# A change to a kernel

A Trainium2 kernel in raw Bass. Each change is traced through the code before it is run; then its result is given, and at the end why.

## The inputs

From the reference program:

~~~python
kernel_name = 'mk_sandwich_d1_jaxref_r8_5bbef2'
~~~

The reference program's inputs, by name, type and shape:

~~~text
L0_attn_hidden_states: float32 [1, 1024, 512]
L0_attn_in_proj_w: float32 [18560, 512]
L0_attn_conv_w: float32 [10240, 1, 4]
L0_attn_conv_b: float32 [10240]
L0_attn_dt_bias: float32 [128]
L0_attn_A_log: float32 [128]
L0_attn_D: float32 [128]
L0_attn_norm_weight: float32 [8192]
L0_attn_out_proj_w: float32 [512, 8192]
L0_ffn_W_gate: float32 [1376, 512]
L0_ffn_W_up: float32 [1376, 512]
L0_ffn_W_down: float32 [512, 1376]
~~~

## The kernel

This version passes the check below. Parts that the changes do not touch are left out, as marked.

~~~python
from contextlib import ExitStack
import concourse.bass as bass
from concourse import mybir
F32 = mybir.dt.float32
F32R = mybir.dt.float32r
BF16 = mybir.dt.bfloat16
ALU = mybir.AluOpType
ACT = mybir.ActivationFunctionType
P = 128
L = 1024
NC = L // P
HID = 512
KC = HID // P
HEADS = 128
HD = 64
G = 8
# ... lines 17 to 21 left out
BANK = 512
# ... lines 23 to 27 left out
def wait(eng, sem, value):
    if isinstance(value, int) and value <= 0:
        return
    eng.wait_ge(sem, value)
def project(pe, out, w_hi, w_lo, x_hi, x_lo, cols):
    for kc in range(KC):
        w = slice(kc * P, (kc + 1) * P)
        pe.matmul(out, w_hi[:, w], x_hi[:, kc, cols], start=(kc == 0), stop=False)
        pe.matmul(out, w_hi[:, w], x_lo[:, kc, cols], start=False, stop=False)
        last = pe.matmul(out, w_lo[:, w], x_hi[:, kc, cols], start=False, stop=(kc == KC - 1))
# ... lines 38 to 42 left out
def build(nc, x, w_bcdt, w_main, w_ffn, w_down, bc_par, conv_par, norm_w, dt_bias, a_log,
          ident_c, tri_c, after_c, ones_c, rows_c, out):
    ctx = ExitStack()
    with ctx:
        def sb(name, shape, dt, stack=ctx):
            return stack.enter_context(nc.sbuf_tensor(name, shape, dt))
        bcg_dram = nc.dram_tensor("bcg_scratch", (NC, P, G, 3, P), F32, kind="Internal").ap()
        acs_dram = nc.dram_tensor("acs_scratch", (G, G, 3, 2, L), BF16, kind="Internal").ap()
        dts_dram = nc.dram_tensor("dts_scratch", (G, P, 3, NC, 16), F32, kind="Internal").ap()
        psum = ctx.enter_context(nc.psum_tensor("psum", [P, 8 * BANK], F32))
        def banks(b, n=1):
            return psum[:, b * BANK:(b + n) * BANK]
        xT_hi = sb("xT_hi", [P, KC, L], F32R)
        xT_lo = sb("xT_lo", [P, KC, L], F32R)
# ... lines 57 to 62 left out
        w_raw = [sb(f"w_raw{s}", [P, KC * P], F32) for s in range(4)]
        hb = [sb(f"hb{s}", [P, L], F32) for s in range(2)]
# ... lines 65 to 69 left out
        sums_mv = sb("sums_mv", [KS, UP, L], BF16)
        sums_st = sb("sums_st", [KS, 2, L], BF16)
# ... lines 72 to 74 left out
        def sem(name):
            return ctx.enter_context(nc.semaphore(name))
        s_pat = sem("h_pat")
        hs_raw = [sem(f"h_raw{s}") for s in range(4)]
        hs_cpar = sem("h_cpar")
        f_raw = [sem(f"f_raw{s}") for s in range(4)]
        f_hi, f_lo = sem("f_hi"), sem("f_lo")
        f_x = [sem(f"f_x{p}") for p in range(NC // 2)]
        f_bn, f_st, f_var, f_rstd, f_n1, f_add, f_xn = (
            sem("f_" + n) for n in ("bn", "st", "var", "rstd", "n1", "add", "xn"))
        f_xt, f_xh, f_xl = sem("f_xt"), sem("f_xh"), sem("f_xl")
# ... lines 86 to 89 left out
def row_stats(dve, src, stats, mv, tiles, s_bn, s_st, count):
    for t in tiles:
# ... lines 92 to 94 left out
    for t in tiles:
        last = dve.bn_aggr(mv[:, t, :], stats[:, t, :])
    last.then_inc(s_st, 1)
def row_deviation(act, mv, rstd, eps_t, tiles, s_st, s_var, count):
    ts = slice(tiles[0], tiles[-1] + 1)
    act.wait_ge(s_st, count)
    act.activation(rstd[:, ts], mv[:, ts, 1], ACT.Sqrt, bias=eps_t[:, :]).then_inc(s_var, 1)
def normalise(dve, dst, src, mv, rstd, tiles, s_var, s_rstd, count, s_done):
    ts = slice(tiles[0], tiles[-1] + 1)
    dve.wait_ge(s_var, count)
    dve.reciprocal(rstd[:, ts], rstd[:, ts]).then_inc(s_rstd, 1)
    dve.wait_ge(s_rstd, count)
    for t in tiles:
        dve.tensor_scalar(dst(t), src(t), mv[:, t, 0:1], rstd[:, t:t + 1], ALU.subtract, ALU.mult)\
# ... lines 109 to 122 left out
def rows_lo(dve, t, xT_hi, xT_lo, banks, s_xh, s_xl):
    dve.wait_ge(s_xh, t + 1)
    dve.tensor_tensor(xT_lo[:, :, t * P:(t + 1) * P], banks(4 + t % 4).rearrange("p (k t) -> p k t", k=KC),
                      xT_hi[:, :, t * P:(t + 1) * P].bitcast(F32), ALU.subtract).then_inc(s_xl, 1)
class Between:
    def __init__(self, a):
        self.acc, self.rows, self.mv, self.rstd, self.stats, self.eps_t = (
            a[n] for n in ("acc", "rows_sb", "mv", "rstd", "stats", "eps_t"))
        self.xT_hi, self.xT_lo, self.banks, self.ident = (a[n] for n in ("xT_hi", "xT_lo", "banks", "ident"))
        self.x, self.bn, self.st, self.var, self.rs, self.n1, self.added, self.xn = (
            a["f_" + n] for n in ("x", "bn", "st", "var", "rstd", "n1", "add", "xn"))
# ... lines 134 to 158 left out
    def gpsimd(self, pool, half):
        for p in (2 * half, 2 * half + 1):
            pool.wait_ge(self.x[p], 16)
            pool.wait_ge(self.n1, 2 * p + 2)
            for t in pair(p):
                last = pool.tensor_tensor(self.acc[:, t, :], self.acc[:, t, :], self.rows[:, t, :], ALU.add)
# ... lines 165 to 174 left out
            transpose_rows(pe, t, self.rows, self.banks, self.ident, self.xn, self.xl, self.xt)
def ffn_split_hi(act, a, n, s_mm):
    act.wait_ge(a["f_raw"][n % 4], 16 * (n // 4 + 1))
    wait(act, s_mm, n - 1)
    act.activation(a["w_hi"][n % 2][:, :], a["w_raw"][n % 4][:, :], ACT.Copy).then_inc(a["f_hi"], 1)
def ffn_split_lo(dve, a, n):
    dve.wait_ge(a["f_hi"], n + 1)
    dve.tensor_tensor(a["w_lo"][n % 2][:, :], a["w_raw"][n % 4][:, :], a["w_hi"][n % 2][:, :].bitcast(F32),
                      ALU.subtract).then_inc(a["f_lo"], 1)
def prologue(nc, a):
    x, w_bcdt = a["x"], a["w_bcdt"]
    bcg_dram, acs_dram, banks, psum = a["bcg_dram"], a["acs_dram"], a["banks"], a["psum"]
    xT_hi, xT_lo, acc, ident, tri, ones = (a[n] for n in ("xT_hi", "xT_lo", "acc", "ident", "tri", "ones"))
    dts_dram, w_main = a["dts_dram"], a["w_main"]
    w_hi, w_lo, w_raw, hb, mv, rstd, eps_t, x_sb, stats = (
        a[n] for n in ("w_hi", "w_lo", "w_raw", "hb", "mv", "rstd", "eps_t", "rows_sb", "stats"))
    sums_mv, sums_st, half_st, rows_f = (a[n] for n in ("sums_mv", "sums_st", "half_st", "rows_f"))
    ctx = ExitStack()
    with ctx:
        def sb(name, shape, dt):
            return ctx.enter_context(nc.sbuf_tensor(name, shape, dt))
        def sem(name):
            return ctx.enter_context(nc.semaphore("p_" + name))
        xn = sb("pxn", [P, NC, HID], F32)
        after = sb("pafter", [P, P], F32)
        bias = sb("pbias", [P, 1], F32)
        alog_b = sb("palog", [P, HEADS], F32)
        zr = sb("pzr", [P, L], F32)
        e = sb("pe_", [P, L], F32)
        w1 = sb("pw1", [P, L], F32)
        ln = sb("pln", [P, L], F32)
        d = sb("pd", [P, L], F32)
        m0 = sb("pm0", [P, L], F32)
        dt_s = sb("pdt", [P, L], F32)
        dt_t = sb("pdt_t", [P, NC, HEADS], F32)
        to_end = sb("pto_end", [P, NC, HEADS], F32)
# ... lines 211 to 217 stand in the diff
        s_const, s_par = sem("const"), sem("par")
        s_x = [sem(f"x{p}") for p in range(NC // 2)]
        s_rows, s_pat = sem("rows"), a["s_pat"]
        s_cpar = [sem("cpar0"), sem("cpar1")]
        s_raw = [sem(f"raw{s}") for s in range(2)]
# ... lines 223 to 230 stand in the diff
        s_cv = s_taps[2]
        s_silu, s_tr, s_tev, s_gm, s_gmv = sem("silu"), sem("tr"), sem("tev"), sem("gm"), sem("gmv")
        s_stb, s_stc, s_stg = sem("stb"), sem("stc"), sem("stg")
        U = [banks(4, 2), banks(6, 2)]
        TR, GP = banks(0, 2), banks(2, 2)
        with nc.Block() as block:
            @block.sync
            def _(sp):
                for p in range(NC // 2):
                    sp.dma_start(x_sb[:, 2 * p:2 * p + 2, :],
                                 x[2 * p * P:(2 * p + 2) * P, :].rearrange("(t p) d -> p t d", p=P))\
                      .then_inc(s_x[p], 16)
                    if p == 0:
                        sp.dma_start(ident[:, :], a["ident_c"]).then_inc(s_const, 16)
                        sp.dma_start(rows_f[:, :], a["rows_c"]).then_inc(s_rows, 16)
                sp.dma_start(bias[:, :], a["dt_bias"].rearrange("(p o) -> p o", o=1)).then_inc(s_par, 16)
                for n in range(2):
                    sp.dma_start(w_raw[n][:, :], w_bcdt[n]).then_inc(s_raw[n], 16)
                sp.dma_start(tri[:, :], a["tri_c"]).then_inc(s_par, 16)
                sp.dma_start(after[:, :], a["after_c"]).then_inc(s_par, 16)
                sp.dma_start(ones[:, :], a["ones_c"]).then_inc(s_par, 16)
                sp.dma_start(alog_b[:, :], a["a_log"].partition_broadcast(P)).then_inc(s_par, 16)
                for k in range(2):
                    sp.dma_start(cpar[k][:, :], a["bc_par"][k]).then_inc(s_cpar[k], 16)
                sp.wait_ge(s_lo, 1)
                sp.dma_start(w_raw[0][:, :], w_bcdt[2]).then_inc(s_raw[0], 16)
                for n in range(2, 4):
                    sp.dma_start(w_raw[n][:, :], w_main[0, n]).then_inc(a["hs_raw"][n], 16)
                sp.dma_start(a["cpar"][:, :, :], a["conv_par"][0]).then_inc(a["hs_cpar"], 16)
                def store_bg(g):
                    sp.wait_ge(s_tev, g + 1)
                    sp.dma_start(bcg_dram[:, :, g, 0, :].rearrange("c p n -> p c n"), b_st[:, :, :])\
                      .then_inc(s_stb, 16)
# ... lines 264 to 288 stand in the diff
                store_bg(G - 1)
                sp.wait_ge(s_stb, 16 * G)
                sp.wait_ge(s_stc, 16 * G)
                sp.wait_ge(s_stg, 16 * G)
                sp.wait_ge(s_part, 16 * 48)
                sp.wait_ge(s_tabst, 16)
            @block.gpsimd
            def _(pool):
                pool.memset(acc[:, :, :], 0.0)
                pool.wait_ge(s_rows, 16)
                pool.tensor_copy(sums_mv[:, :, :], rows_f[:, 0:4].unsqueeze(2).to_broadcast([KS, UP, L]))\
                    .then_inc(s_pat, 1)
                pool.tensor_copy(sums_st[:, :, :], rows_f[:, 4:6].unsqueeze(2).to_broadcast([KS, 2, L]))\
                    .then_inc(s_pat, 1)
                pool.tensor_copy(half_st[:, :].rearrange("k (r d) -> k r d", r=2),
                                 rows_f[:, 6:8].unsqueeze(2).to_broadcast([KS, 2, HD])).then_inc(s_pat, 1)
                pool.wait_ge(s_tab, 2)
                pool.wait_ge(s_dec, 1)
                pool.dma_start(dts_dram.rearrange("J p k c h -> p k J (c h)"),
                             dts[:, :, :, :, :].rearrange("p k J c h -> p k J (c h)")).then_inc(s_tabst, 16)
                pool.wait_ge(s_keep, 3)
                for p3 in range(3):
                    for J in range(G):
                        for r in range(2):
                            h = 16 * J + 8 * r
                            pool.dma_start(acs_dram[J, :, p3, r, :], part[p3][h:h + 8, :])\
                              .then_inc(s_part, 16)
            def split_hi(act, n, slot, raw_count):
                wait(act, s_raw[slot], 16 * raw_count)
                wait(act, s_mm, n - 1)
                act.activation(w_hi[slot][:, :], w_raw[slot][:, :], ACT.Copy).then_inc(s_hi, 1)
            def split_lo(dve, n, slot):
                dve.wait_ge(s_hi, n + 1)
                dve.tensor_tensor(w_lo[slot][:, :], w_raw[slot][:, :], w_hi[slot][:, :].bitcast(F32),
                                  ALU.subtract).then_inc(s_lo, 1)
            @block.scalar
            def _(act):
                def deviation(p):
                    row_deviation(act, mv, rstd, eps_t, pair(p), s_st, s_var, p + 1)
                def high(p):
                    for t in pair(p):
                        rows_hi(act, t, xT_hi, banks, s_xt, s_xh)
                act.wait_ge(s_eps, 1)
                deviation(0)
                deviation(1)
                deviation(2)
                high(0)
                deviation(3)
                split_hi(act, 0, 0, 1)
                high(1)
                split_hi(act, 1, 1, 1)
                high(2)
                high(3)
                act.wait_ge(s_par, 16 * 5)
                act.activation(alog_b[:, :], alog_b[:, :], ACT.Exp).then_inc(s_act, 1)
                act.wait_ge(s_mm, 1)
                act.activation(e[:, :], banks(0, 2), ACT.Abs, bias=bias[:, :]).then_inc(s_act, 1)
                act.wait_ge(s_act, 2)
                act.activation(e[:, :], e[:, :], ACT.Exp, scale=-1.0).then_inc(s_act, 1)
# ... lines 348 to 357 stand in the diff
                       .then_inc(s_dec, 1)
                    act.wait_ge(s_cum, 2)
                    act.activation(to_end[:, :, :], banks(0, 2).rearrange("p (c h) -> p c h", h=HEADS),
# ... lines 361 to 367 stand in the diff
                        m = 2 * g + k
                        act.wait_ge(s_mm, m + 2)
                        if not k and more:
                            split_hi(act, 2 * g + 3, 1, g + 2)
                        if before:
                            act.wait_ge(s_gm, g)
                            if k:
                                act.wait_ge(s_stc, 16 * g)
# ... lines 376 to 381 stand in the diff
                            act.activation(b_st[:, :, :], TR.rearrange("p (c n) -> p c n", n=P), ACT.Copy)\
                               .then_inc(s_tev, 1)
# ... lines 384 to 392 stand in the diff
                act.wait_ge(s_stb, 16 * (G - 1))
                act.activation(b_st[:, :, :], TR.rearrange("p (c n) -> p c n", n=P), ACT.Copy)\
                   .then_inc(s_tev, 1)
            @block.vector
            def _(dve):
                dve.memset(eps_t[:, :], EPS).then_inc(s_eps, 1)
                def x_tile(t):
                    return x_sb[:, t, :]
                def xn_tile(t):
                    return xn[:, t, :]
                def statistics(p):
                    dve.wait_ge(s_x[p], 16)
                    row_stats(dve, x_tile, stats, mv, pair(p), s_bn, s_st, p + 1)
                def norm(p):
                    normalise(dve, xn_tile, x_tile, mv, rstd, pair(p), s_var, s_rstd, p + 1, s_xn)
                def low(p):
                    for t in pair(p):
                        rows_lo(dve, t, xT_hi, xT_lo, banks, s_xh, s_xl)
                statistics(0)
                statistics(1)
                norm(0)
                statistics(2)
                norm(1)
                low(0)
                statistics(3)
                norm(2)
                split_lo(dve, 0, 0)
                low(1)
                norm(3)
                split_lo(dve, 1, 1)
                low(2)
                low(3)
                dve.wait_ge(s_par, 16 * 5)
                dve.wait_ge(s_mm, 1)
                soft = [0]
                def step(ins):
                    soft[0] += 1
                    ins.then_inc(s_soft, 1)
                    dve.wait_ge(s_soft, soft[0])
                dve.wait_ge(s_act, 2)
                step(dve.tensor_scalar(zr[:, :], banks(0, 2), bias[:, :], 0.0, ALU.add, ALU.max))
                dve.wait_ge(s_act, 3)
                step(dve.tensor_scalar(w1[:, :], e[:, :], 1.0, None, ALU.add))
                split_lo(dve, 2, 0)
# ... lines 437 to 467 stand in the diff
                        m = 2 * g + k
                        if not k and more:
# ... lines 470 to 478 stand in the diff
                        dve.scalar_tensor_tensor(hb[k][:, s:], U[k][:, :L - s], cpar[k][:, TAPS - 1 - s:TAPS - s],
                                                 hb[k][:, s:], ALU.mult, ALU.add).then_inc(s_taps[s - 1], 1)
                        if s < TAPS - 1:
                            dve.wait_ge(s_taps[s - 1], m + 1)
                def mask_products(g):
                    dve.wait_ge(s_gm, g + 1)
                    wait(dve, s_stg, 16 * g)
# ... lines 486 to 495 stand in the diff
            @block.tensor
            def _(pe):
                pe.wait_ge(s_const, 16)
                def dt_half(h):
                    pe.wait_ge(s_xl, 4 * h + 4)
                    return project(pe, banks(h), w_hi[0], w_lo[0], xT_hi, xT_lo, slice(h * BANK, (h + 1) * BANK))
                for t in range(NC // 2):
                    transpose_rows(pe, t, xn, banks, ident, s_xn, s_xl, s_xt)
                pe.wait_ge(s_lo, 1)
                for t in range(NC // 2, NC - 2):
                    transpose_rows(pe, t, xn, banks, ident, s_xn, s_xl, s_xt)
                dt_half(0)
                for t in range(NC - 2, NC):
# ... lines 509 to 516 stand in the diff
                def cumulate():
# ... lines 518 to 523 stand in the diff
                    last.then_inc(s_cum, 1)
                    for n in range(2):
                        last = pe.matmul(banks(n), after[:, :], fl[:, n * BANK:(n + 1) * BANK],
                                         start=True, stop=True)
                    last.then_inc(s_cum, 1)
                    pe.wait_ge(s_dec, 1)
                    for c in range(NC):
                        last = pe.matmul(banks(2, 2)[:, c * P:(c + 1) * P], adt[:, c, :], tri[:, :],
                                         start=True, stop=True)
                    last.then_inc(s_cum, 1)
                def proj(g, k):
                    n = 2 * g + k + 1
                    pe.wait_ge(s_lo, n + 1)
                    wait(pe, s_cv, 2 * g + k - 1)
                    for h in range(2):
                        last = project(pe, U[k][:, h * BANK:(h + 1) * BANK], w_hi[n0(k)], w_lo[n0(k)],
                                       xT_hi, xT_lo, slice(h * BANK, (h + 1) * BANK))
                    last.then_inc(s_mm, 1)
                def n0(k):
                    return 1 - k
                def products(g):
# ... lines 545 to 557 stand in the diff
                        last = pe.matmul(GP[:, cs], hb[0][:, cs], hb[1][:, cs], start=True, stop=True)
                    last.then_inc(s_gm, 1)
                def group(g):
                    proj(g, 0)
                    products(g - 1)
# ... lines 563 to 574 stand in the diff
    w_main, banks = a["w_main"], a["banks"]
    bcg_dram, acs_dram, dts_dram = a["bcg_dram"], a["acs_dram"], a["dts_dram"]
    sums_mv, sums_st, half_st, cpar = (a[n] for n in ("sums_mv", "sums_st", "half_st", "cpar"))
    x, hst, between = a["x"], a["rows_sb"], Between(a)
    xT_hi, xT_lo, acc, ident, ones = (a[n] for n in ("xT_hi", "xT_lo", "acc", "ident", "ones"))
    w_hi, w_lo, w_raw, hb = (a[n] for n in ("w_hi", "w_lo", "w_raw", "hb"))
    ctx = ExitStack()
    with ctx:
        def sb(name, shape, dt):
            return ctx.enter_context(nc.sbuf_tensor(name, shape, dt))
        def sem(name):
            return ctx.enter_context(nc.semaphore("h_" + name))
        UC = UP * P
        hsc = sb("hsc", [P, 2 * UP, L], F32)
        gate = sb("gate", [P, UP, L], F32)
        bcg = [sb(f"bcg{s}", [P, UP, 3, P], F32) for s in range(2)]
        dts = sb("dts", [P, 3, NC, 16], F32)
        m_t = [sb(f"m_t{s}", [P, 2, UC], F32) for s in range(2)]
        edec = [sb(f"edec{s}", [P, UC], F32) for s in range(2)]
        xdt = [sb(f"xdt{s}", [P, UC], F32) for s in range(2)]
        xdec = [sb(f"xdec{s}", [P, UC], F32) for s in range(2)]
        state = [sb(f"state{s}", [P, UC], F32) for s in range(2)]
        carried = sb("carried", [P, UC], F32)
        y_off = sb("y_off", [P, UC], F32)
        sq_acc = sb("sq_acc", [P, L], F32)
        g_hi = [sb(f"g_hi{s}", [P, BANK], F32R) for s in range(2)]
        g_lo = [sb(f"g_lo{s}", [P, BANK], F32R) for s in range(2)]
        rs = sb("rs", [P, NC], F32)
        nwt = sb("nwt", [P, 2 * UP], F32)
        s_raw, s_cpar = a["hs_raw"], a["hs_cpar"]
        s_hi, s_lo, s_mm = sem("hi"), sem("lo"), sem("mm")
        s_sums, s_nwt, s_dts = sem("sums"), sem("nwt"), sem("dts")
        s_bcg = [sem(f"bcg{s}") for s in range(2)]
        s_tap, s_taps = sem("tap"), [sem("taps0"), sem("taps1"), sem("cv")]
        s_cv = s_taps[2]
        s_silu, s_skip, s_tr, s_tev = sem("silu"), sem("skip"), sem("tr"), sem("tev")
        s_d, s_dabs, s_dexp, s_e, s_eexp, s_m = (sem(n) for n in ("d", "dabs", "dexp", "e", "eexp", "m"))
        s_xdt, s_xdec, s_carry, s_state = sem("xdt"), sem("xdec"), sem("carry"), sem("state")
        s_yo, s_s, s_yd, s_t1, s_y1, s_y2 = (sem(n) for n in ("yo", "s", "yd", "t1", "y1", "y2"))
        s_g, s_gev, s_gs, s_xg, s_sq, s_sa = (sem(n) for n in ("g", "gev", "gs", "xg", "sq", "sa"))
        s_ghi, s_glo, s_rp, s_rv, s_rq, s_rr, s_acc = (
            sem(n) for n in ("ghi", "glo", "rp", "rv", "rq", "rr", "acc"))
# ... lines 617 to 623 left out
        def tok(c):
            return slice(c * P, (c + 1) * P)
        def by_head(k, c, q):
            v = dts[:, k, c, :].rearrange("s (r q i) -> s q i r", r=2, q=2)[:, q]
# ... lines 628 to 640 left out
        with nc.Block() as block:
            @block.sync
            def _(sp):
                def load_w(J, n):
                    src = n if n < 2 * UT else 2 * UT + (n - 2 * UT) % G
                    wait(sp, s_lo, JW * J + max(n - 3, 0))
                    sp.dma_start(w_raw[n % 4][:, :], w_main[J, src]).then_inc(s_raw[n % 4], 16)
# ... lines 648 to 671 left out
                def norm_group(J, loaded):
# ... lines 673 to 678 left out
                    sp.dma_start(dts[:, :, :, :], dts_dram[J]).then_inc(s_dts, 16)
                    wait(sp, s_lo, JW * J)
# ... lines 681 to 686 left out
                with sp.Fori(1, G) as J:
                    norm_group(J, False)
                for n in range(4):
                    sp.wait_ge(s_lo, JW * G - 3 + n)
                    sp.dma_start(w_raw[n][:, :], a["w_ffn"][n]).then_inc(a["f_raw"][n], 16)
            def split_hi(act, J, n):
                s = n % 2
                act.wait_ge(s_raw[n % 4], 16 * (JW // 4) * J + 16 * (n // 4 + 1))
                wait(act, s_mm, JW * J + max(n - 1, 0))
                if n < 2 * UT:
                    ins = act.activation(w_hi[s][:, :], w_raw[n % 4][:, :], ACT.Copy)
                else:
                    i = (n - 2 * UT) % G
                    ins = act.activation(w_hi[s][:, :], w_raw[n % 4][:, :], ACT.Copy, scale=nwt[:, i:i + 1])
                ins.then_inc(s_hi, 1)
            def split_lo(dve, J, n):
                s = n % 2
                dve.wait_ge(s_hi, JW * J + n + 1)
                if n < 2 * UT:
                    ins = dve.tensor_tensor(w_lo[s][:, :], w_raw[n % 4][:, :], w_hi[s][:, :].bitcast(F32),
                                            ALU.subtract)
                else:
                    i = (n - 2 * UT) % G
                    ins = dve.scalar_tensor_tensor(w_lo[s][:, :], w_raw[n % 4][:, :], nwt[:, i:i + 1],
                                                   w_hi[s][:, :].bitcast(F32), ALU.mult, ALU.subtract)
                ins.then_inc(s_lo, 1)
            @block.scalar
            def _(act):
                def evacuate(J, q, i):
# ... lines 716 to 719 left out
                    act.activation(hst[:, :, i * P:(i + 1) * P], TR.rearrange("p (c n) -> p c n", n=P), ACT.Copy)\
                       .then_inc(s_tev, 1)
# ... lines 722 to 732 left out
                def evacuate_gate(J, q, j):
# ... lines 734 to 741 left out
                    act.activation(gate[:, i, (j % 2) * BANK:(j % 2 + 1) * BANK], GATE[j % 2], ACT.Copy)\
# ... lines 743 to 799 left out
                def norm_group(J):
                    unit(J, 0)
                    unit(J, 1)
                    for k in range(-1, 2 * G):
                        if k + 1 < 2 * G:
# ... lines 805 to 809 left out
                            act.activation(g_hi[(k + 1) % 2][:, :], hsc[:, i, half * BANK:(half + 1) * BANK],
# ... lines 811 to 821 left out
                with act.Fori(1, G) as J:
# ... lines 823 to 828 left out
            def _(dve):
                def scale_dt(J, q, c):
                    if c == 0:
                        dve.wait_ge(s_tev, tile4(J, q, UP))
# ... lines 833 to 849 left out
                def add_rows(J, half):
                    dve.wait_ge(s_mm, JW * J + 2 * UT + G * (half + 1))
                    for t in range(4):
                        row = 4 * half + t
                        last = dve.scalar_tensor_tensor(acc[:, row, :], banks(4 - 4 * half + t), rs[:, row:row + 1],
                                                        acc[:, row, :], ALU.mult, ALU.add)
                    last.then_inc(s_acc, 1)
                def unit(J, q):
                    first = UT * q
                    for i in range(UP):
                        m = tile4(J, q, i)
                        dve.wait_ge(s_tap, m + 1)
                        for s in range(1, TAPS):
                            dve.scalar_tensor_tensor(hb[i % 2][:, s:], U[i % 2][:, :L - s],
                                                     cpar[:, 4 * q + i, TAPS - 1 - s:TAPS - s],
                                                     hb[i % 2][:, s:], ALU.mult, ALU.add)\
# ... lines 866 to 875 left out
                    for c in range(NC):
# ... lines 877 to 884 left out
                        if c < NC - 1:
                            dve.wait_ge(s_s, done7(J, q, c + 1))
                            if c:
                                dve.wait_ge(s_carry, done6(J, q, c))
                                ins = dve.tensor_tensor(state[(c + 1) % 2][:, :], carried[:, :], ST, ALU.add)
# ... lines 890 to 893 left out
                        dve.tensor_tensor(y, y, YD.rearrange("p (i l) -> p i l", i=UP), ALU.add)\
# ... lines 895 to 897 left out
                        if c:
                            dve.wait_ge(s_y1, done8(J, q, c) + 1)
                            dve.wait_ge(s_t1, done7(J, q, c))
                            dve.tensor_tensor(y, y, y_off[:, :].rearrange("p (i l) -> p i l", i=UP), ALU.add)\
# ... lines 902 to 904 left out
                def norm_group(J, behind):
# ... lines 906 to 911 left out
                    for k in range(-1, 2 * G):
                        if k + 1 < 2 * G:
# ... lines 914 to 917 left out
                            dve.tensor_tensor(g_lo[(k + 1) % 2][:, :], hsc[:, i, half * BANK:(half + 1) * BANK],
                                              g_hi[(k + 1) % 2][:, :].bitcast(F32), ALU.subtract)\
# ... lines 920 to 922 left out
                        if k == AHEAD + 1:
                            dve.wait_ge(s_rp, J + 1)
                            dve.tensor_scalar(rs[:, :], banks(0)[:, 0:NC], 1.0 / (G * P), EPS,
                                              ALU.mult, ALU.add).then_inc(s_rv, 1)
                        if k == AHEAD + 4:
                            dve.wait_ge(s_rq, J + 1)
                            dve.reciprocal(rs[:, :], rs[:, :]).then_inc(s_rr, 1)
# ... lines 930 to 933 left out
                with dve.Fori(1, G) as J:
# ... lines 935 to 941 left out
            def _(pool):
                def scale_decay(J, q, c):
                    if c == 0:
                        pool.wait_ge(s_tev, tile4(J, q, UP))
# ... lines 946 to 949 left out
                def add_squares(J, q, i):
                    pool.wait_ge(s_sq, tile4(J, q, i) + 1)
                    wait(pool, s_sa, summed(J, q, i) - 1)
                    pool.tensor_tensor(sq_acc[:, :], sq_acc[:, :], gate[:, i, :], ALU.add).then_inc(s_sa, 1)
                def unit(J, q):
                    for i in range(UP):
# ... lines 956 to 958 left out
                        pool.tensor_tensor(hsc[:, 4 * q + i, :], hb[i % 2][:, :],
                                           cpar[:, 4 * q + i, TAPS + 1:TAPS + 2].to_broadcast([P, L]),
# ... lines 961 to 977 left out
                with pool.Fori(1, G) as J:
# ... lines 979 to 987 left out
            def _(pe):
                def transposes(J, q, i):
                    m = tile4(J, q, i)
                    pe.wait_ge(s_silu, m + 1)
                    if i:
                        pe.wait_ge(s_tev, m)
# ... lines 994 to 1009 left out
                def hs_tile(J, q, i):
# ... lines 1011 to 1020 left out
                    pe.wait_ge(s_lo, JW * J + n + 1)
                    for h in range(2):
                        last = project(pe, U[i % 2][:, h * BANK:(h + 1) * BANK], w_hi[n % 2], w_lo[n % 2],
                                       xT_hi, xT_lo, slice(h * BANK, (h + 1) * BANK))
                    last.then_inc(s_mm, 1)
                def gate_half(J, q, j):
# ... lines 1027 to 1029 left out
                    pe.wait_ge(s_lo, JW * J + n + 1)
                    last = project(pe, GATE[s], w_hi[n % 2], w_lo[n % 2], xT_hi, xT_lo,
                                   slice(s * BANK, (s + 1) * BANK))
                    last.then_inc(s_mm if s else s_g, 1)
                def unit(J, q):
# ... lines 1035 to 1050 left out
                    for c in range(NC):
# ... lines 1052 to 1060 left out
                        else:
                            pe.wait_ge(s_tev, tile4(J, q, UP))
# ... lines 1063 to 1084 left out
                def norm_group(J):
# ... lines 1086 to 1090 left out
                    for k in range(2 * G):
# ... lines 1092 to 1096 left out
                        pe.wait_ge(s_lo, JW * J + 2 * UT + k + 1)
# ... lines 1098 to 1110 left out
                with pe.Fori(1, G) as J:
# ... lines 1112 to 1114 left out
def ffn(nc, a):
    w_ffn, w_down, out, banks = a["w_ffn"], a["w_down"], a["out"], a["banks"]
    xT_hi, xT_lo, acc, rows_sb = (a[n] for n in ("xT_hi", "xT_lo", "acc", "rows_sb"))
    w_hi, w_lo, w_raw, hb, mv, rstd, eps_t, stats = (
        a[n] for n in ("w_hi", "w_lo", "w_raw", "hb", "mv", "rstd", "eps_t", "stats"))
    between = Between(a)
    s_raw, s_lo, s_xl = a["f_raw"], a["f_lo"], a["f_xl"]
    ctx = ExitStack()
    with ctx:
        def sb(name, shape, dt):
            return ctx.enter_context(nc.sbuf_tensor(name, shape, dt))
        def sem(name):
            return ctx.enter_context(nc.semaphore("f_" + name))
        h_ff = sb("h_ff", [P, FT, L], F32)
        g_hi = [sb(f"fg_hi{s}", [P, BANK], F32R) for s in range(2)]
        g_lo = [sb(f"fg_lo{s}", [P, BANK], F32R) for s in range(2)]
        s_mm, s_silu, s_h, s_ghi, s_glo = (sem(n) for n in ("mm", "silu", "h", "ghi", "glo"))
        s_fin, s_obn, s_ost, s_ovar, s_orstd, s_on, s_sum, s_out = (
            sem(n) for n in ("fin", "obn", "ost", "ovar", "orstd", "on", "sum", "out"))
# ... lines 1134 to 1136 left out
        with nc.Block() as block:
            @block.sync
            def _(sp):
                for n in range(4, NW):
                    sp.wait_ge(s_lo, n - 3)
                    src = w_ffn[n] if n < NT else w_down[(n - NT) % FT]
                    sp.dma_start(w_raw[n % 4][:, :], src).then_inc(s_raw[n % 4], 16)
# ... lines 1144 to 1151 left out
            def _(act):
# ... lines 1153 to 1164 left out
                for k in range(2 * FT):
# ... lines 1166 to 1170 left out
                    act.activation(g_hi[k % 2][:, :], h_ff[:, f, half * BANK:(half + 1) * BANK], ACT.Copy)\
# ... lines 1172 to 1177 left out
            def _(dve):
# ... lines 1179 to 1191 left out
                def last_norm(j):
                    normalise(dve, rows_tile, row_bank, mv, rstd, LAST[j], s_ovar, s_orstd, j + 1, s_on)
                    for t in LAST[j]:
                        dve.wait_ge(s_on, t + 1)
                        dve.tensor_tensor(rows_sb[:, t, :], rows_sb[:, t, :], acc[:, t, :], ALU.add)\
# ... lines 1197 to 1206 left out
                for k in range(2 * FT):
# ... lines 1208 to 1211 left out
                    dve.tensor_tensor(g_lo[k % 2][:, :], h_ff[:, f, half * BANK:(half + 1) * BANK],
                                      g_hi[k % 2][:, :].bitcast(F32), ALU.subtract).then_inc(s_glo, 1)
# ... lines 1214 to 1223 left out
            def _(pe):
                def tile_half(n, h):
                    return project(pe, banks(4 * (n // 2 % 2) + 2 * (n % 2) + h), w_hi[n % 2], w_lo[n % 2],
                                   xT_hi, xT_lo, slice(h * BANK, (h + 1) * BANK))
                pe.wait_ge(s_lo, 2)
# ... lines 1229 to 1234 left out
                for n in range(2, NT):
                    pe.wait_ge(s_lo, n + 1)
# ... lines 1237 to 1240 left out
                for k in range(2 * FT):
                    half, f = divmod(k, FT)
                    pe.wait_ge(s_glo, k + 1)
                    pe.wait_ge(s_lo, NT + k + 1)
                    for t in range(4):
                        last = out_rows(pe, banks(4 - 4 * half + t), g_hi[k % 2], g_lo[k % 2], w_hi[k % 2],
                                        w_lo[k % 2], slice(t * P, (t + 1) * P), f == 0, f == FT - 1)
# ... lines 1248 to 1250 left out
def kernel(**inputs):
# ... lines 1252 to 1255 left out
    inter, hid = HEADS * HD, HID
# ... lines 1257 to 1261 left out
    def tiles(w):
# ... lines 1263 to 1266 left out
    w_bcdt = tiles(np.concatenate([dt[None], bc]))
    hs_t = tiles(pairs_first(hs).reshape(-1, P, hid)).reshape(G, 2, UP, P, KC * P)
    gate_t = tiles(pairs_first(gate).reshape(-1, P, hid)).reshape(G, 2, UP, P, KC * P)
# ... lines 1270 to 1279 left out
    w_ffn = tiles(np.stack([wg, wu], 1).reshape(2 * FT, P, hid))
# ... lines 1281 to 1283 left out
    for part in range(3):
        for i in range(UP):
            rows[KR + UP * part + i, i] = -1.0
            for r in range(2):
                row = 8 * part + UP * r + i
                rows[row, 4 + r] = 1.0
                rows[row, 6 + r] = 1.0
    arrays = {
        "x": a["attn_hidden_states"].reshape(L, hid),
        "w_bcdt": w_bcdt, "w_main": w_main, "w_ffn": w_ffn, "w_down": w_down,
# ... lines 1294 to 1305 left out
    out = nc.dram_tensor("out", (L, hid), F32, kind="ExternalOutput").ap()
    build(nc, *aps, out)
    r = run_bass_kernel_spmd(nc, [arrays], core_ids=[0])
    return r.results[0]["out"].reshape(1, L, hid)
~~~

## The check

Each version is built for the chip and then run in the instruction-level simulator with its race detector on. The run must end, and the outputs must be finite and agree with the reference within bounds. A version can fail by a data race, a semaphore race, a deadlock, NaN or inf, wrong values, a read of memory that it has not written, or a refusal by the build. The simulator fills memory that was never written with NaN and refuses most reads of bytes that still belong to an earlier tile. The race detector takes semaphore waits and drains, with what follows from them, as order. Queue order serves between TensorE's matmuls and transposes, except in the row-tile case below; on another engine it does not order a compute instruction's write after an earlier compute instruction's read, whatever the distance. It also counts as data races, when nothing orders them, two engines on one PSUM bank and 32-partition quadrant, reads included; two matmuls from different row tiles of one tiling mode into one bank and quadrant; and two Pool instructions in which different Q7 cores both read or both write the same 16 partitions, the cores being counted from each operand's start partition. A wait on an engine's compute instruction covers its earlier compute instructions. Most reads of SBUF or PSUM bytes last written under another tensor's name are refused, padding included.

## Change 1, to the kernel above

~~~diff
--- before.py
+++ after.py
@@ -211,7 +211,7 @@
         dts = sb("pdts", [P, 3, G, NC, 16], F32)
         adt = sb("padt", [P, NC, HEADS], F32)
         part = [sb(f"ppart{n}", [HEADS, L], BF16) for n in range(3)]
-        rest = [sb("prest", [HEADS, L], F32)]
+        rest = sb("prest", [HEADS, L], F32)
         cpar = [sb(f"pcpar{k}", [P, TAPS + 1], F32) for k in range(2)]
         b_st = sb("pb_st", [P, NC, P], F32)
         g_st = sb("pg_st", [P, NC, P], F32)
@@ -223,8 +223,8 @@
         s_hi, s_lo, s_mm = sem("hi"), sem("lo"), sem("mm")
         s_bn, s_st, s_var, s_rstd, s_xn = sem("bn"), sem("stats"), sem("var"), sem("rstd"), sem("xn")
         s_xt, s_xh, s_xl, s_eps = sem("xt"), sem("xh"), sem("xl"), sem("eps")
-        s_soft, s_act, s_dtt, s_dtv, s_adt, s_cum, s_dec = (
-            sem(n) for n in ("soft", "act", "dtt", "dtv", "adt", "cum", "dec"))
+        s_soft, s_act, s_dt, s_dtt, s_dtv, s_adt, s_cum, s_dec = (
+            sem(n) for n in ("soft", "act", "dt", "dtt", "dtv", "adt", "cum", "dec"))
         s_tab, s_tabst = sem("tab"), sem("tabst")
         s_part, s_parta, s_keep = sem("part"), sem("parta"), sem("keep")
         s_tap, s_taps = sem("tap"), [sem("taps0"), sem("taps1"), sem("cv")]
@@ -264,25 +264,29 @@
                     sp.wait_ge(s_gmv, g + 1)
                     sp.dma_start(bcg_dram[:, :, g, 2, :].rearrange("c p n -> p c n"), g_st[:, :, :])\
                       .then_inc(s_stg, 16)
-                def group(g, more, before):
-                    if more:
-                        sp.wait_ge(s_lo, 2 * g + 2)
-                        sp.dma_start(w_raw[1][:, :], w_bcdt[2 * g + 3]).then_inc(s_raw[1], 16)
+                def group(g, tiles, before):
+                    if before:
+                        store_bg(g - 1)
+                    if tiles:
                         sp.wait_ge(s_lo, 2 * g + 3)
                         sp.dma_start(w_raw[0][:, :], w_bcdt[2 * g + 4]).then_inc(s_raw[0], 16)
-                    if before:
-                        store_bg(g - 1)
+                    if tiles == 2:
+                        sp.wait_ge(s_lo, 2 * g + 4)
+                        sp.dma_start(w_raw[1][:, :], w_bcdt[2 * g + 5]).then_inc(s_raw[1], 16)
                     sp.wait_ge(s_silu, 2 * g + 2)
                     sp.dma_start(bcg_dram[:, :, g, 1, :].rearrange("c p n -> p c n"),
                                  hb[1][:, :].rearrange("p (c n) -> p c n", n=P)).then_inc(s_stc, 16)
-                    if more:
+                    if tiles:
                         for k in range(2):
                             sp.dma_start(cpar[k][:, :], a["bc_par"][2 * g + 2 + k]).then_inc(s_cpar[k], 16)
-                group(0, True, False)
-                group(1, True, True)
-                with sp.Fori(2, G - 1) as g:
-                    group(g, True, True)
-                group(G - 1, False, True)
+                sp.wait_ge(s_lo, 2)
+                sp.dma_start(w_raw[1][:, :], w_bcdt[3]).then_inc(s_raw[1], 16)
+                group(0, 2, False)
+                group(1, 2, True)
+                with sp.Fori(2, G - 2) as g:
+                    group(g, 2, True)
+                group(G - 2, 1, True)
+                group(G - 1, 0, True)
                 sp.wait_ge(s_lo, 2 * G + 1)
                 for n in range(2):
                     sp.dma_start(w_raw[n][:, :], w_main[0, n]).then_inc(a["hs_raw"][n], 16)
@@ -348,10 +352,11 @@
                 split_hi(act, 2, 0, 2)
                 act.wait_ge(s_soft, 2)
                 act.activation(ln[:, :], w1[:, :], ACT.Ln).then_inc(s_act, 1)
-                def decays():
+                def dt_rows():
                     act.wait_ge(s_dtt, 1)
                     act.activation(dt_t[:, :, :], banks(0, 2).rearrange("p (c h) -> p c h", h=HEADS), ACT.Copy)\
                        .then_inc(s_dtv, 1)
+                def decays():
                     act.wait_ge(s_cum, 1)
                     act.activation(dts[:, 2, :, :, :].rearrange("p J c h -> p c J h"),
                                    banks(2, 2).rearrange("p (c J h) -> p c J h", c=NC, J=G), ACT.Exp)\
@@ -361,7 +366,7 @@
                                    ACT.Exp).then_inc(s_dec, 1)
                     act.wait_ge(s_cum, 3)
                     act.activation(part[0][:, :], banks(2, 2), ACT.Copy).then_inc(s_parta, 1)
-                def group(g, more, before):
+                def group(g, more, before, with_decays=False):
                     if before:
                         split_hi(act, 2 * g + 2, 0, g + 2)
                     for k in range(2):
@@ -376,6 +381,8 @@
                         act.wait_ge(s_cpar[k], 16 * g + 16)
                         act.activation(hb[k][:, :], U[k], ACT.Identity, bias=cpar[k][:, TAPS:TAPS + 1],
                                        scale=cpar[k][:, TAPS - 1:TAPS]).then_inc(s_tap, 1)
+                        if not k and with_decays:
+                            decays()
                         if not k and before:
                             act.wait_ge(s_tr, g)
                             wait(act, s_stb, 16 * (g - 1))
@@ -384,9 +391,10 @@
                         act.wait_ge(s_cv, m + 1)
                         act.activation(hb[k][:, :], hb[k][:, :], ACT.Silu).then_inc(s_silu, 1)
                 group(0, True, False)
-                decays()
                 group(1, True, True)
-                with act.Fori(2, G - 1) as g:
+                dt_rows()
+                group(2, True, True, True)
+                with act.Fori(3, G - 1) as g:
                     group(g, True, True)
                 group(G - 1, False, True)
                 act.wait_ge(s_tr, G)
@@ -437,31 +445,37 @@
                 step(dve.tensor_scalar(d[:, :], w1[:, :], 1.0, None, ALU.subtract))
                 step(dve.tensor_scalar(m0[:, :], d[:, :], 0.0, None, ALU.is_equal))
                 step(dve.tensor_tensor(d[:, :], d[:, :], m0[:, :], ALU.add))
-                step(dve.reciprocal(d[:, :], d[:, :]))
+                def invert(h):
+                    cols = slice(h * BANK, (h + 1) * BANK)
+                    step(dve.reciprocal(d[:, cols], d[:, cols]))
                 def softplus():
                     dve.wait_ge(s_act, 4)
                     step(dve.tensor_tensor(d[:, :], d[:, :], ln[:, :], ALU.mult))
                     step(dve.tensor_tensor(d[:, :], d[:, :], m0[:, :], ALU.add))
                     step(dve.tensor_tensor(d[:, :], d[:, :], e[:, :], ALU.mult))
-                    dve.tensor_tensor(dt_s[:, :], zr[:, :], d[:, :], ALU.add).then_inc(s_soft, 1)
-                def tables():
+                def dt_sum():
+                    dve.tensor_tensor(dt_s[:, :], zr[:, :], d[:, :], ALU.add).then_inc(s_dt, 1)
+                def a_dt():
                     dve.wait_ge(s_dtv, 1)
                     dve.scalar_tensor_tensor(adt[:, :, :], dt_t[:, :, :], -1.0,
                                              alog_b[:, :].unsqueeze(1).to_broadcast([P, NC, HEADS]),
                                              ALU.mult, ALU.mult).then_inc(s_adt, 1)
                     dt_v = dt_t[:, :, :].rearrange("p c (J h) -> p c J h", J=G)
                     dve.tensor_copy(dts[:, 0, :, :, :].rearrange("p J c h -> p c J h"), dt_v).then_inc(s_tab, 1)
+                def first_rest():
+                    dve.wait_ge(s_parta, 1)
+                    dve.tensor_tensor(rest[:, :], banks(2, 2), part[0][:, :], ALU.subtract).then_inc(s_keep, 1)
+                def tables():
+                    dve.wait_ge(s_keep, 1)
+                    dve.tensor_copy(part[1][:, :], rest[:, :]).then_inc(s_keep, 1)
+                    dve.wait_ge(s_keep, 2)
+                    dve.tensor_tensor(part[2][:, :], rest[:, :], part[1][:, :], ALU.subtract).then_inc(s_keep, 1)
                     dve.wait_ge(s_dec, 2)
-                    dve.tensor_tensor(dts[:, 1, :, :, :].rearrange("p J c h -> p c J h"), dt_v,
+                    dve.tensor_tensor(dts[:, 1, :, :, :].rearrange("p J c h -> p c J h"),
+                                      dt_t[:, :, :].rearrange("p c (J h) -> p c J h", J=G),
                                       to_end[:, :, :].rearrange("p c (J h) -> p c J h", J=G), ALU.mult)\
                        .then_inc(s_tab, 1)
-                    dve.wait_ge(s_parta, 1)
-                    dve.tensor_tensor(rest[0][:, :], banks(2, 2), part[0][:, :], ALU.subtract).then_inc(s_keep, 1)
-                    dve.wait_ge(s_keep, 1)
-                    dve.tensor_copy(part[1][:, :], rest[0][:, :]).then_inc(s_keep, 1)
-                    dve.wait_ge(s_keep, 2)
-                    dve.tensor_tensor(part[2][:, :], rest[0][:, :], part[1][:, :], ALU.subtract).then_inc(s_keep, 1)
-                def group(g, more, before):
+                def group(g, more, before, behind_b=None, behind_c=None):
                     if before:
                         split_lo(dve, 2 * g + 2, 0)
                     for k in range(2):
@@ -470,9 +484,10 @@
                             split_lo(dve, 2 * g + 3, 1)
                         if k and before:
                             mask_products(g - 1)
-                        if k and not before:
-                            softplus()
                         taps(m, k)
+                        chore = (behind_b, behind_c)[k]
+                        if chore:
+                            chore()
                 def taps(m, k):
                     dve.wait_ge(s_tap, m + 1)
                     for s in range(1, TAPS):
@@ -486,10 +501,11 @@
                     dve.tensor_tensor(g_st[:, :, :], GP.rearrange("p (c n) -> p c n", n=P),
                                       tri[:, :].unsqueeze(1).to_broadcast([P, NC, P]), ALU.mult)\
                        .then_inc(s_gmv, 1)
-                group(0, True, False)
-                tables()
-                group(1, True, True)
-                with dve.Fori(2, G - 1) as g:
+                group(0, True, False, lambda: invert(0), lambda: invert(1))
+                group(1, True, True, softplus, dt_sum)
+                a_dt()
+                group(2, True, True, first_rest, tables)
+                with dve.Fori(3, G - 1) as g:
                     group(g, True, True)
                 group(G - 1, False, True)
                 mask_products(G - 1)
@@ -509,8 +525,8 @@
                     transpose_rows(pe, t, xn, banks, ident, s_xn, s_xl, s_xt)
                 dt_half(1).then_inc(s_mm, 1)
                 def dt_rows():
-                    pe.wait_ge(s_soft, 10)
-                    pe.wait_ge(s_act, 3)
+                    pe.wait_ge(s_dt, 1)
+                    pe.wait_ge(s_tev, 1)
                     for c in range(NC):
                         last = pe.transpose(banks(0, 2)[:, c * P:(c + 1) * P], dt_s[:, c * P:(c + 1) * P], ident[:, :])
                     last.then_inc(s_dtt, 1)
@@ -518,6 +534,7 @@
                     pe.wait_ge(s_adt, 1)
                     pe.wait_ge(s_par, 16 * 5)
                     fl = adt[:, :, :].rearrange("p c h -> p (c h)")
+                    pe.wait_ge(s_gmv, 1)
                     for n in range(2):
                         last = pe.matmul(banks(2 + n), ones[:, :], fl[:, n * BANK:(n + 1) * BANK],
                                          start=True, stop=True)
@@ -545,13 +562,16 @@
                     pe.wait_ge(s_silu, 2 * g + 1)
                     wait(pe, s_tev, g)
                     if isinstance(g, int) and g == 0:
+                        pe.wait_ge(s_soft, 1)
+                        pe.wait_ge(s_act, 2)
+                    if isinstance(g, int) and g == 1:
                         pe.wait_ge(s_dec, 2)
                     for c in range(NC):
                         last = pe.transpose(TR[:, c * P:(c + 1) * P], hb[0][:, c * P:(c + 1) * P], ident[:, :])
                     last.then_inc(s_tr, 1)
                     pe.wait_ge(s_silu, 2 * g + 2)
                     wait(pe, s_gmv, g)
-                    if isinstance(g, int) and g == 0:
+                    if isinstance(g, int) and g == 1:
                         pe.wait_ge(s_keep, 1)
                     for c in range(NC):
                         cs = slice(c * P, (c + 1) * P)
@@ -563,12 +583,15 @@
                     proj(g, 1)
                 proj(0, 0)
                 proj(0, 1)
-                dt_rows()
                 proj(1, 0)
-                cumulate()
                 products(0)
                 proj(1, 1)
-                with pe.Fori(2, G) as g:
+                dt_rows()
+                proj(2, 0)
+                cumulate()
+                products(1)
+                proj(2, 1)
+                with pe.Fori(3, G) as g:
                     group(g)
                 products(G - 1)
 def heads(nc, a):
~~~

### Trace

1. Hunks in the diff's order.
- `rest`: a list of one tensor becomes a plain tensor, same shape.
- New semaphore `s_dt`.
- Sync `group`: `store_bg` moves to the front; weight loads are re-indexed (`2*g+4`, `2*g+5`, gated by `tiles`); `w_bcdt[3]` loads before group 0; `Fori(2, G - 2)` with the last two groups peeled.
- Scalar: `decays` is split into `dt_rows` and `decays`; `decays` is called inside `group(2)`, k=0, after the `hb[0]` write.
- Vector: the reciprocal is split in halves (`invert`); `softplus`, `dt_sum`, `first_rest` and `tables` are placed as chores behind taps, and `a_dt` is called between group(1) and group(2).
- Tensor: `dt_rows` waits on `s_dt` and `s_tev`; `cumulate` gains `s_gmv >= 1`; the `s_dec` and `s_keep` waits move from products(0) to products(1); the order of calls changes. Banks 0-1 (`TR`) and 2-3 (`GP`) are shared with the dt work.

2. `rest`. Do all uses match? `first_rest` writes `rest[:, :]`, and `tables` reads it after `s_keep >= 1` and `>= 2`. No `rest[0]` remains in the new code. The bytes are the same, so space is unaffected.

3. Sync loads. Is each weight tile loaded once, into a free slot?
- Before the groups: `s_lo >= 2`, then w_bcdt[3] into slot 1.
- g=0: `s_lo >= 3` loads tile 4, `s_lo >= 4` loads tile 5.
- g=1: tiles 6 and 7. Middle g=3: 10 and 11. g=5, the last loop trip: 14 and 15. g=6: only 16. g=7: none.
- The total is 0..16, which is 2G+1 = 17 tiles.
- Slot 0 at g was last read by split n=2g+2, and `s_lo >= 2g+3` covers both the Scalar and the Vector reads, since `split_lo` waits for `s_hi`. Slot 1 at g is covered the same way by `2g+4`.
- Scalar's raw counts in group(g) are g+2 on both slots. Loads 0,2,..,2g+2 and 1,3,..,2g+3 give exactly g+2 each, issued by sync group(g-1).

4. Does moving `store_bg(g-1)` ahead of those loads hold anything up? It waits for `s_tev >= g` and `s_gmv >= g`, both produced in compute group g. Compute group g uses weights and `cpar` issued by sync group(g-1). No cycle arises from sync.

5. Softplus chain. Steps on `s_soft`: zr 1, w1 2, d 3, m0 4, d 5, invert(0) 6, invert(1) 7, then softplus 8 to 10. The old `pe.wait_ge(s_soft, 10)` is gone, replaced by `s_dt >= 1`, incremented by `dt_sum` alone. Each step waits for its own count, so `d` is complete in both halves before `softplus`. Scalar's `s_soft >= 2` for `Ln` still means w1.

6. Banks 0-1 in products(0). The dt projections there are read by Scalar's Abs (`s_act` 2) and Vector's zr (`s_soft` 1). products(0) waits for both before its transposes, so the reuse is ordered. PE `dt_rows` then overwrites `TR` after `s_tev >= 1`, which is Scalar's `b_st` copy in group(1).

7. Groups 0 and 1 by hand. `s_mm` after the dt projection is 1; proj(0,0) gives 2, proj(0,1) 3, proj(1,0) 4. Scalar group(0) waits for 2 and 3, and its Silus give `s_silu` 1 and 2. products(0) then runs and `s_gm` = 1. Scalar group(1), k=0 needs `s_mm >= 4` and `s_gm >= 1`: both met. Its copy raises `s_tev` to 1. proj(1,1) gives `s_mm` 5, k=1 completes, and `s_silu` reaches 4. Vector's group(1) runs `softplus`, `mask_products(0)` (`s_gmv` = 1) and `dt_sum` (`s_dt` = 1).

8. PE `dt_rows` passes: `s_dt` 1 and `s_tev` 1. Scalar's `dt_rows` sees `s_dtt` 1 and raises `s_dtv` to 1; Vector's `a_dt` raises `s_adt` to 1. proj(2,0) needs `s_lo >= 6` and `s_cv >= 3`, both met in group(1), and `s_mm` becomes 6.

9. PE `cumulate`: `s_adt >= 1`, `s_par`, and `s_gmv >= 1` all pass. Banks 2-3 are written (`s_cum` 1), then banks 0-1 (`s_cum` 2). Next comes `pe.wait_ge(s_dec, 1)`. Who raises `s_dec`? Only the two Exp activations in Scalar's `decays`.

10. Where is Scalar? In group(2, with_decays): `split_hi(6, 0, 4)` passes with `s_raw[0]` 64 and `s_mm >= 5`. At k=0, m=4: `s_mm >= 6` passes, and `split_hi(7, 1, 4)` passes. Then `if before: act.wait_ge(s_gm, g)` with g=2 asks for `s_gm >= 2`. Only after it stand the `hb[0]` activation and `if not k and with_decays: decays()`.

11. Can `s_gm` be 2 by then? The only increment is `last.then_inc(s_gm, 1)` at the end of `products`, once per call. products(0) gave 1. products(1) stands after `cumulate` in the PE stream: `proj(2, 0)`, `cumulate()`, `products(1)`. PE is stopped inside `cumulate` at `s_dec >= 1`, so products(1) is never issued. Besides, products(1) waits for `s_dec >= 2` itself before its transposes, so the order of the two calls alone is not what closes the cycle.

12. Could the wait be off by one, meaning an earlier product? Group(1) waited for 1 and was met by products(0), so group(2)'s 2 names products(1), which reads `hb[0]` of group 1. The wait is the real guard on overwriting `hb[0]`. In the earlier version `decays()` ran between group(0) and group(1), ahead of any `s_gm` wait, and `cumulate` preceded products(0), so no such loop existed.

13. Do other engines escape the cycle? Vector's group(2) does `split_lo(6)` and `split_lo(7)`, then waits in taps for `s_tap >= 5`, which Scalar's blocked activation would raise. Sync passes group(1), then stops in group(2) at `store_bg(1)` on `s_tev >= 2`. Pool waits at `s_tab >= 2`. Nothing else raises `s_dec` or `s_gm`.

14. Remaining places, briefly. `first_rest` follows taps(4,0), and its `s_parta` comes from `decays`, so it would come after the stop. Operands are legal: one PSUM input in the subtraction, `part` in SBUF, and Pool takes no PSUM. No unordered access was found before the stop: `GP` reuse by `cumulate` is closed by `s_gmv`, and bank 0-1 reuse by `s_adt` through `s_dtv`.

15. Weighing. The cycle is Scalar at `s_gm >= 2`, PE at `s_dec >= 1`, each held by the other, on every schedule. The build has no evident reason to refuse, and nothing earlier fails. The forecast is a deadlock in the prologue at group 2.

Verdict before the run: it deadlocks (chance of passing: 3 in 100).

### Result

The version deadlocked.

~~~text
DeadlockException: Deadlock detected!
simulate(): machine quiescent with 41 timeline(s) still parked — deadlock:
  core 0 I-191: parked on SemWait { wait: SyncWait { sync_type: semaphore, id: 157, ant_name: Some("p_tab"), wait_mode: sem_ge_imm, wait_value: Some(2), wait_reg: None }, receive_overhead_ns: 8 }
  core 0 I-328: parked on SemWait { wait: SyncWait { sync_type: semaphore, id: 169, ant_name: Some("p_gm"), wait_mode: sem_ge_imm, wait_value: Some(2), wait_reg: None }, receive_overhead_ns: 4 }
  core 0 I-554: parked on SemWait { wait: SyncWait { sync_type: semaphore, id: 162, ant_name: Some("p_tap"), wait_mode: sem_ge_imm, wait_value: Some(5), wait_reg: None }, receive_overhead_ns: 7 }
  core 0 I-8075: parked on SemWait { wait: SyncWait { sync_type: semaphore, id: 168, ant_name: Some("p_tev"), wait_mode: sem_ge_reg, wait_value: None, wait_reg: Some("SP_SP___fori_94_i_snap_97") }, receive_overhead_ns: 0 }
  core 0 I-876: parked on SemWait { wait: SyncWait { sync_type: semaphore, id: 156, ant_name: Some("p_dec"), wait_mode: sem_ge_imm, wait_value: Some(1), wait_reg: None }, receive_overhead_ns: 29 }
[cut]
~~~

## Trying a fix

Steps 10 and 11 found this: in the message `p_gm` for 2 is Scalar's wait ahead of `hb[0]`, and `p_dec` for 1 is PE's in `cumulate`. A repair must also release `s_keep >= 1` in products(1), since `first_rest` sits behind taps that await `p_tap` 5.

~~~diff
--- before.py
+++ after.py
@@ -375,4 +375,6 @@
                         if not k and more:
                             split_hi(act, 2 * g + 3, 1, g + 2)
+                        if not k and with_decays:
+                            decays()
                         if before:
                             act.wait_ge(s_gm, g)
@@ -382,6 +384,4 @@
                         act.activation(hb[k][:, :], U[k], ACT.Identity, bias=cpar[k][:, TAPS:TAPS + 1],
                                        scale=cpar[k][:, TAPS - 1:TAPS]).then_inc(s_tap, 1)
-                        if not k and with_decays:
-                            decays()
                         if not k and before:
                             act.wait_ge(s_tr, g)
@@ -476,5 +476,5 @@
                                       to_end[:, :, :].rearrange("p c (J h) -> p c J h", J=G), ALU.mult)\
                        .then_inc(s_tab, 1)
-                def group(g, more, before, behind_b=None, behind_c=None):
+                def group(g, more, before, behind_b=None, behind_c=None, ahead=None):
                     if before:
                         split_lo(dve, 2 * g + 2, 0)
@@ -485,4 +485,6 @@
                         if k and before:
                             mask_products(g - 1)
+                        if not k and ahead:
+                            ahead()
                         taps(m, k)
                         chore = (behind_b, behind_c)[k]
@@ -505,5 +507,5 @@
                 group(1, True, True, softplus, dt_sum)
                 a_dt()
-                group(2, True, True, first_rest, tables)
+                group(2, True, True, None, tables, first_rest)
                 with dve.Fori(3, G - 1) as g:
                     group(g, True, True)
~~~

After `split_hi(7)`, Scalar's `decays` needs only `s_cum` and raises `s_dec` to 2 and `s_parta` to 1. Vector's `first_rest` then raises `s_keep` to 1 before the taps, so products(1) can raise `s_gm` to 2 and free `hb[0]`. No count changes, and the bank guards `s_dec`, `s_keep` and `s_gmv` stay. The risk is a race after group 2 that the deadlock hid; the printed lines show none. Chance of passing: 90 in 100.

The patched version passed the check.

The run confirms that both moves together complete the check; neither was run alone, so the need for the `first_rest` move rests on the code, and the patched version was not run on a chip. The patch removes both cycles without a new wait. It gives up the placement of `decays` behind group 2's first `hb[0]` activation and of `first_rest` behind the first taps.

## Why change 1 failed

The deciding rule comes from the code: two or more waits deadlock on every schedule when they form a ring, in which the only increment that each needs stands behind the next wait in that wait's engine stream. Here the ring has two waits; the one through `s_keep`, `s_tap` and `s_gm` has three. Before the change, `decays()` and `tables()` ran between groups 0 and 1, ahead of any `s_gm` wait, and `cumulate()` preceded `products(0)`. The Trainium skill's "Debugging Trainium Hangs" lists unsatisfiable semaphore waits as a cause, so a chip would hang too.

The trace in hindsight. Step 11 decided it, on steps 9 and 10, which hold. Step 14 is incomplete: it places `first_rest` after `taps(4,0)` but does not follow `s_keep` to `products(1)`, so the second cycle goes unnamed. That cycle never showed in a run of its own; the patched version removes it together with the first. The result bears out step 13's list of the other stopped engines.

To carry over. When a block is moved later in an engine's stream, list the waits now ahead of it and check whether the increment each needs depends on that block through the streams of other engines. After one cycle is found, repeat this for the other blocks moved with it.
